# A change to a kernel

A Trainium2 kernel in raw Bass. Each change is traced through the code before it is run; then its result is given, and at the end why.

## The inputs

The reference program's inputs, by name, type and shape:

~~~text
x: float32 [1, 2048, 256]
ctx_1024: float32 [1, 1601, 256]
mask_BxSxS2_ik1: int32 [1, 2048, 1601]
L0_attn_wq: float32 [256, 256]
L0_attn_w_down: float32 [256, 128]
L0_attn_wk_up: float32 [128, 256]
L0_attn_wv_up: float32 [128, 256]
L0_attn_wo: float32 [256, 256]
L0_xattn_Wq: float32 [1024, 256]
L0_xattn_bq: float32 [1024]
L0_xattn_Wk: float32 [1024, 256]
L0_xattn_bk: float32 [1024]
L0_xattn_Wv: float32 [1024, 256]
L0_xattn_bv: float32 [1024]
L0_xattn_Wo: float32 [256, 1024]
L0_xattn_bo: float32 [256]
L0_ffn_weight: float32 [256, 256]
L0_ffn_ln_gamma: float32 [256]
L0_ffn_ln_beta: float32 [256]
~~~

## The kernel

This version passes the check below. Parts that the changes do not touch are left out, as marked.

~~~python
from contextlib import ExitStack
import concourse.bass as bass
from concourse import mybir
F32 = mybir.dt.float32
BF16 = mybir.dt.bfloat16
I32 = mybir.dt.int32
U32 = mybir.dt.uint32
ALU = mybir.AluOpType
ACT = mybir.ActivationFunctionType
AX_X = mybir.AxisListType.X
ReduceOp = bass.bass_isa.ReduceOp
P = 128
T, E = 2048, 256
EC = E // P
H, D = 16, 16
HALF = D // 2
TILES = T // P
BLK = 512
NB = T // BLK
TPB = BLK // P
PAGE = 64
G = 4
NG = H // G
VW = D + 1
LN_EPS = 1e-5
ATTN_SCALE = float(D) ** -0.5
Q_PIECES = [0, 0, 0, 1, 1, 2]
K_PIECES = [0, 1, 2, 0, 1, 0]
TERM_ROWS = D * len(Q_PIECES)
SHIFT_ROWS = 2
SHIFTED = TERM_ROWS + SHIFT_ROWS
STACK = SHIFTED + TPB
S2 = 1601
S2_TILES = -(-S2 // P)
S2_TAIL = S2 - (S2_TILES - 1) * P
DH = 1024
HC = DH // P
X_SCALE = float(DH) ** -0.5
X_FILL = -(2.0 ** 15) / X_SCALE
QB, FFN_EPS, FFN_LN_EPS = 128.0, 1e-5, 1e-3
def banks(psum, first, n=1):
    return psum[:, first * BLK:(first + n) * BLK]
def load_stack(dma, io, q_rows, k_rows, b, loaded):
    row = H * BLK
    d = [io["pieces"][s, b] for s in range(2)]
    for n, rows in ((0, 3), (1, 2), (2, 1)):
        at = sum(D * Q_PIECES.count(m) for m in range(n))
        src = bass.AP(d[0].tensor, d[0].offset + n * D * row, [[0, rows], [row, D], [1, row]])
        dma.dma_start(q_rows[at:at + D * rows, :, :].rearrange("p h t -> p (h t)"), src).then_inc(loaded, 16)
    for at, rows in ((0, 3), (3, 2), (5, 1)):
        src = bass.AP(d[1].tensor, d[1].offset, [[row, D * rows], [1, row]])
        dst = k_rows[D * at:D * (at + rows), :, :].rearrange("p h t -> p (h t)")
        dma.dma_start(dst, src).then_inc(loaded, 16)
def copies(order_of, n):
    return [j for j, m in enumerate(order_of) if m == n]
PLACED = [16 * 2 * (Q_PIECES.count(n) + K_PIECES.count(n)) for n in range(3)]
def load_extra_rows(dma, io, q_rows, k_rows, loaded):
    for name, rows in (("q_extra", q_rows), ("k_extra", k_rows)):
        table = io[name]
        src = bass.AP(table.tensor, 0, [[BLK, STACK - TERM_ROWS], [0, H], [1, BLK]]).bitcast(BF16)
        dma.dma_start(rows[TERM_ROWS:STACK, :, :], src).then_inc(loaded, 16)
def front_views(q_stacks):
    room = (("cw_q", HC, E + 1), ("wo", EC, E), ("b_k", HC, 1), ("b_v", HC, 1), ("cw_o", 5, E)), \
           (("cw_k", HC, E), ("cw_v", HC, E)), \
           (("ctx_t", EC, S2), ("cw_o_rest", HC - 5, E))
    views = {}
    for stack, names in zip(q_stacks, room):
        flat, at = stack[:, :, :].rearrange("p h t -> p (h t)").bitcast(F32), 0
        for name, chunks, width in names:
            views[name] = flat[:, at:at + chunks * width].rearrange("p (c e) -> p c e", c=chunks)
            at += chunks * width
    return views
TURN_LAG = 3
AHEAD = [(10, 10), (14, 14), (18, 18), (24, 24)]
def max_units(b):
    units = [[(h, r, c, BLK, 0)] for c in range(b) for r in range(TPB) for h in range(G)]
    for r in range(TPB):
        keys = P * (r + 1)
        per = BLK // keys
        per = per if G % per == 0 else 1
        units += [[(h + n, r, b, keys, n * keys) for n in range(per)] for h in range(0, G, per)]
    return units
def self_attention(nc, ctx, io, keep, psum):
    def sb(name, shape, dt=F32):
        return ctx.enter_context(nc.sbuf_tensor(name, shape, dt))
    def sem(name):
        return ctx.enter_context(nc.semaphore(name))
    x, ident, v_all, attn = keep["x"], keep["ident"], keep["v_all"], keep["attn"]
    q_stack, k_stack = keep["q_stack"], keep["k_stack"]
    v_group = sb("v_group", [P, TILES, G, VW])
    probs = sb("probs", [P, 2, G, BLK])
# ... lines 92 to 96 left out
    def whole(tile):
        return tile[:, :, :].rearrange("p h t -> p (h t)")
    half = 4 * BLK
    rot, rest = (whole(q_stack[2]).bitcast(F32)[:, n * half:(n + 1) * half].rearrange("p (u t) -> p u t", u=4)
                 for n in range(2))
    prod_a, prod_b = (whole(q_stack[3]).bitcast(F32)[:, n * half:(n + 1) * half].rearrange("p (u t) -> p u t", u=4)
                      for n in range(2))
    piece = [whole((k_stack[2], k_stack[2], k_stack[3])[n])[:, n % 2 * 2 * half:(n % 2 + 1) * 2 * half]
             .rearrange("p (r u t) -> p r u t", r=2, u=4) for n in range(3)]
    xn_t = whole(k_stack[3]).bitcast(F32)[:, half:2 * half].rearrange("p (r c t) -> p r c t", r=2, c=EC)
    cos, sin = (probs[:, n, :, :] for n in range(2))
    room = out_t[:, :, :].rearrange("p g t -> p (g t)")
# ... lines 109 to 123 left out
    o_bank = banks(psum, 4)
    m_bank = [banks(psum, n) for n in (5, 6, 7)]
    x_loaded = [sem(f"x_loaded{b}") for b in range(NB)]
    ident_loaded = sem("ident_loaded")
    w_loaded = sem("w_loaded")
    rope_loaded = [sem(f"rope_loaded{b}") for b in range(NB)]
    const_ready = sem("const_ready")
    stats_done = sem("stats_done")
    mv_done = sem("mv_done")
    var_done = sem("var_done")
    rstd_done = sem("rstd_done")
    xn_ready = sem("xn_ready")
    xt_ready = sem("xt_ready")
    xt_copied = sem("xt_copied")
    lat_ready = sem("lat_ready")
    lat_copied = sem("lat_copied")
    v_ready = sem("v_ready")
    v_copied = sem("v_copied")
    qk_ready = sem("qk_ready")
    prod_done = sem("prod_done")
    rot_done = sem("rot_done")
    rest_done = sem("rest_done")
    piece_done = [sem(f"piece_done{n}") for n in range(3)]
    piece_sent = [sem(f"piece_sent{n}") for n in range(3)]
    placed = [[sem(f"placed{b}_{n}") for n in range(3)] for b in range(2)]
    stack_loaded = [sem(f"stack_loaded{b}") for b in range(2, NB)]
    extra_loaded = [sem(f"extra_loaded{b}") for b in range(NB)]
    o_cleared = sem("o_cleared")
    m_ready = sem("m_ready")
    m_read = sem("m_read")
    neg_max_done = sem("neg_max_done")
    shift_done = sem("shift_done")
    shift_sent = sem("shift_sent")
    prefetched = sem("prefetched")
    s_ready = sem("s_ready")
    exp_done = sem("exp_done")
    v_staged = sem("v_staged")
    pv_done = sem("pv_done")
    o_copied = sem("o_copied")
    o_turned = sem("o_turned")
    rsum_done = sem("rsum_done")
    out_done = sem("out_done")
    units = [max_units(b) for b in range(NB)]
    steps = [TPB * (b + 1) for b in range(NB)]
    order = [(b, g) for b in range(NB) for g in range(NG)]
    stream = []
    for k, (b, _) in enumerate(order):
        stream += [("unit", k, n) for n in range(len(units[b]))]
        if k:
            stream.insert(len(stream) - len(units[b]) + TURN_LAG, ("turn", k - 1, 0))
    stream.append(("turn", len(order) - 1, 0))
    def cut(k):
        if k + 2 >= len(order):
            return len(stream)
        b, g = order[k + 2]
        return stream.index(("unit", k + 2, 0)) + AHEAD[b][min(g, 1)] + 1
    parts = [stream[:cut(-1)]]
    for k, (b, g) in enumerate(order):
        part = stream[cut(k - 1):cut(k)]
        done = {NG - 2: [k - 2, k - 1] + ([k - 3] if b else []), NG - 1: [k - 1]}.get(g, [])
        for n, kk in enumerate(sorted(done)):
            part.insert(len(part) * (n + 2) // (len(done) + 2), ("out", kk, 0))
        parts.append(part)
    parts.append([("out", len(order) - 1, 0)])
    starts = [sum(len(p) for p in parts[:n]) for n in range(len(parts))]
    part_banks = [[1 if n == len(p) - 1 and n % 3 == 0 else n % 3 for n in range(len(p))] for p in parts]
    bank_of = sum(part_banks, [])
    def since(n, at):
        at += starts[n]
        return next((d for d in range(1, at + 1) if bank_of[at - d] == bank_of[at]), None)
    LOOPED = NG - 2
    def entries_of(b, g):
        static = isinstance(g, int)
        k = b * NG + (g if static else 0)
        for at, (what, kk, n) in enumerate(parts[k + 1]):
            if static:
                yield what, *order[kk], n, starts[k + 1] + at, since(k + 1, at), m_bank[part_banks[k + 1][at]]
            else:
                nearest = min(since(k + 1 + i, at) for i in range(LOOPED))
                yield (what, b, g + (kk - k), n, g * len(parts[k + 1]) + (starts[k + 1] + at), nearest,
                       m_bank[part_banks[k + 1][at]])
    def s_base(b, g):
        return g * steps[b] + NG * sum(steps[:b])
    def index(b, g):
        return g + NG * b
    def first_col(b, s):
        return max(0, s - TPB * b) * P
    def following(b, g):
        if not isinstance(g, int) or g + 1 < NG:
            return b, g + 1
        return (b + 1, 0) if b + 1 < NB else None
    def chunks_before(b, g):
        return g * (b + 1) + NG * sum(range(b + 1))
    def groups(engine, b, body):
        with engine.Fori(0, LOOPED) as g:
            body(b, g)
        for g in range(LOOPED, NG):
            body(b, g)
    with nc.Block() as block:
        @block.sync
        def _(sp):
            x_tiles = io["x"].rearrange("(t p) e -> p t e", p=P)
            for tb in range(NB):
                tiles = slice(tb * TPB, (tb + 1) * TPB)
                sp.dma_start(x[:, tiles, :], x_tiles[:, tiles, :]).then_inc(x_loaded[tb], 16)
                if tb == 0:
                    sp.dma_start(ident[:, :], io["ident"]).then_inc(ident_loaded, 16)
            for b in range(2):
                load_extra_rows(sp, io, q_stack[b], k_stack[b], extra_loaded[b])
            for tb in range(2):
                for n in range(3):
                    for u in range(4):
                        sp.wait_ge(piece_done[n], tb * 4 + u + 1)
                        stack, order_of = ((q_stack, Q_PIECES), (k_stack, K_PIECES))[u // 2]
                        for j in copies(order_of, n):
                            row = D * j + HALF * (u % 2)
                            sp.dma_start(stack[tb][row:row + HALF, :, :], piece[n][:, tb % 2, u, :])\
                                .then_inc(placed[tb][n], 16)
            for tb in range(2, NB):
                for n in range(3):
                    for s in range(2):
                        sp.wait_ge(piece_done[n], tb * 4 + 2 * s + 2)
                        sp.dma_start(io["pieces"][s, tb, n].rearrange("u p t -> p u t"),
                                     piece[n][:, tb % 2, 2 * s:2 * s + 2, :]).then_inc(piece_sent[n], 16)
            for n in range(3):
                sp.wait_ge(placed[1][n], PLACED[n])
                sp.wait_ge(piece_sent[n], 32 * (NB - 2))
            sp.wait_ge(prod_done, 8 * NB)
            sp.wait_ge(v_ready, 2 * NB)
            for b in range(2, NB):
                load_extra_rows(sp, io, q_stack[b], k_stack[b], extra_loaded[b])
                load_stack(sp, io, q_stack[b], k_stack[b], b, stack_loaded[b - 2])
            def prefetch():
                into = front_views(keep["q_stack"])
                for name, source, first, last in (("wo", "wo", 0, EC), ("cw_q", "Wq", 0, HC), ("cw_k", "Wk", 0, HC),
                                                  ("cw_v", "Wv", 0, HC), ("cw_o", "WoT", 0, 5),
                                                  ("cw_o_rest", "WoT", 5, HC)):
                    src = io[source].rearrange("(c p) e -> p c e", p=P)[:, first:last, :]
                    sp.dma_start(into[name][:, :, 0:E], src).then_inc(prefetched, 16)
                sp.dma_start(into["ctx_t"], io["ctxT"].rearrange("(c p) s -> p c s", p=P)).then_inc(prefetched, 16)
                with nc.allow_non_contiguous_dma(reason="bias vectors by partition"):
                    for name, source in (("cw_q", "bq"), ("b_k", "bk"), ("b_v", "bv")):
                        src = io[source].rearrange("(c p o) -> p c o", p=P, o=1)
                        dst = into[name][:, :, E:E + 1] if name == "cw_q" else into[name]
                        sp.dma_start(dst, src).then_inc(prefetched, 16)
            sp.wait_ge(pv_done, s_base(NB - 1, 0))
            sp.wait_ge(shift_sent, 16 * SHIFT_ROWS * (NG * (NB - 1) + 2))
            prefetch()
            sp.wait_ge(shift_sent, 16 * SHIFT_ROWS * NG * NB)
            sp.wait_ge(prefetched, 16 * 10)
        @block.gpsimd
        def _(pool):
            nc.gpsimd.memset(minus_half[:, :], -0.5).then_inc(const_ready, 1)
            nc.gpsimd.memset(eps[:, :], LN_EPS).then_inc(const_ready, 1)
            nc.gpsimd.memset(v_all[:, :, :, D:VW], 1.0).then_inc(const_ready, 1)
            pool.wait_ge(const_ready, 3)
            def norm(tb):
                tiles = slice(tb * TPB, (tb + 1) * TPB)
                pool.wait_ge(mv_done, tb * TPB + TPB)
                nc.gpsimd.tensor_tensor(var[:, tiles], mv[:, tiles, 1], eps[:, :], ALU.add).then_inc(var_done, 1)
                pool.wait_ge(var_done, tb + 1)
                nc.gpsimd.tensor_tensor(rstd[:, tiles], var[:, tiles], minus_half[:, :], ALU.pow)\
                    .then_inc(rstd_done, 1)
            def rotate(tb):
                for u in range(4):
                    pool.wait_ge(prod_done, tb * 8 + 2 * u + 2)
                    if tb:
                        pool.wait_ge(piece_done[0], (tb - 1) * 4 + u + 1)
                        pool.wait_ge(rest_done, (tb - 1) * 4 + u + 1)
                    op = ALU.add if u % 2 else ALU.subtract
                    nc.gpsimd.tensor_tensor(rot[:, u, :], prod_a[:, u, :], prod_b[:, u, :], op).then_inc(rot_done, 1)
            def last_piece(tb):
                if tb >= 2:
                    pool.wait_ge(placed[tb - 2][2], PLACED[2])
                for u in range(4):
                    pool.wait_ge(rest_done, tb * 4 + u + 1)
                    pool.wait_ge(piece_done[1], tb * 4 + u + 1)
                    nc.gpsimd.tensor_tensor(piece[2][:, tb % 2, u, :], rest[:, u, :], piece[1][:, tb % 2, u, :],
                                            ALU.subtract).then_inc(piece_done[2], 1)
            for tb in range(NB):
                norm(tb)
            for tb in range(NB):
                rotate(tb)
                last_piece(tb)
            def stage(b, g, c):
                nc.gpsimd.tensor_copy(v_group[:, c * TPB:(c + 1) * TPB, :, :],
                                      v_all[:, c * TPB:(c + 1) * TPB, bass.ds(g * G, G), :]).then_inc(v_staged, 1)
            pool.wait_ge(v_copied, 2 * NB)
            for b in range(NB):
                for c in range(b + 1):
                    if 0 < b and c < b:
                        pool.wait_ge(pv_done, s_base(b, 0) - steps[b - 1] + (c + 1) * TPB)
                    stage(b, 0, c)
                with pool.Fori(1, NG) as g:
                    for c in range(b + 1):
                        pool.wait_ge(pv_done, s_base(b, g) + ((c + 1) * TPB - steps[b]))
                        stage(b, g, c)
        @block.vector
        def _(dve):
            def measure(tb):
                for k in range(TPB):
                    nc.vector.bn_stats(out=stats[:, tb * TPB + k, :], in_=x[:, tb * TPB + k, :])\
                        .then_inc(stats_done, 1)
                dve.wait_ge(stats_done, tb * TPB + TPB)
                for k in range(TPB):
                    nc.vector.bn_aggr(out=mv[:, tb * TPB + k, :], in_=stats[:, tb * TPB + k, :]).then_inc(mv_done, 1)
            def norm(tb):
                dve.wait_ge(rstd_done, tb + 1)
                for k in range(TPB):
                    t = tb * TPB + k
                    nc.vector.tensor_scalar(xn[:, t, :], x[:, t, :], mv[:, t, 0:1], rstd[:, t:t + 1],
                                            ALU.subtract, ALU.mult).then_inc(xn_ready, 1)
            def turn_by_angle(tb, s):
                dve.wait_ge(qk_ready, tb * 2 + s + 1)
                even, odd = qk_bank[s]
                for u, a, b in ((2 * s, cos, sin), (2 * s + 1, sin, cos)):
                    if tb:
                        dve.wait_ge(rot_done, (tb - 1) * 4 + u + 1)
                    nc.vector.tensor_tensor(prod_a[:, u, :], even, a[:, tb, :], ALU.mult).then_inc(prod_done, 1)
                    nc.vector.tensor_tensor(prod_b[:, u, :], odd, b[:, tb, :], ALU.mult).then_inc(prod_done, 1)
            def remainder(tb):
                for u in range(4):
                    if tb:
                        dve.wait_ge(piece_done[2], (tb - 1) * 4 + u + 1)
                    dve.wait_ge(piece_done[0], tb * 4 + u + 1)
                    nc.vector.tensor_tensor(rest[:, u, :], rot[:, u, :], piece[0][:, tb % 2, u, :],
                                            ALU.subtract).then_inc(rest_done, 1)
            for tb in range(NB):
# ... lines 352 to 361 left out
            def maxima(entries):
                for what, b, g, n, at, _, bank in entries:
                    dve.wait_ge(m_ready, at + 1)
                    if what == "unit":
                        if n == 0:
                            dve.wait_ge(neg_max_done, index(b, g))
                        unit = units[b][n]
                        h, r, c, keys, _ = unit[0]
                        m = len(unit)
                        src = bank[:, 0:m * keys].rearrange("p (m k) -> p m k", m=m)
                        nc.vector.tensor_reduce(part_max[:, h:h + m, r, c:c + 1], src, axis=AX_X,
                                                op=ALU.max).then_inc(m_read, 1)
                        if n == len(units[b]) - 1:
                            dve.wait_ge(m_read, at + 1)
                            nc.vector.tensor_reduce(neg_max[:, :], part_max[:, :, :, 0:b + 1], axis=AX_X, op=ALU.max,
                                                    negate=True).then_inc(neg_max_done, 1)
                    elif what == "turn":
                        dve.wait_ge(shift_sent, index(b, g) * 16 * SHIFT_ROWS)
                        rows = bank[0:G * TPB, 0:P]
                        nc.vector.tensor_copy(shift[:, 0, :], rows).then_inc(shift_done, 1)
                        dve.wait_ge(shift_done, index(b, g) * 2 + 1)
                        nc.vector.tensor_tensor(shift[:, 1, :], rows, shift[:, 0, :],
                                                ALU.subtract).then_inc(shift_done, 1)
                        dve.wait_ge(shift_done, index(b, g) * 2 + 2)
                        dve.sem_inc(m_read, 1)
                    else:
                        if index(b, g):
                            dve.wait_ge(out_done, index(b, g))
                        view = bank.rearrange("p (r h w) -> p r h w", r=TPB, h=G)
                        nc.vector.reciprocal(rsum[:, :, :], view[:, :, :, D]).then_inc(rsum_done, 1)
                        dve.wait_ge(rsum_done, index(b, g) + 1)
                        dst = attn[:, TPB * b:TPB * (b + 1), g * G * D:(g + 1) * G * D]
                        nc.vector.tensor_tensor(dst.rearrange("p r (h d) -> p r h d", h=G), view[:, :, :, 0:D],
                                                rsum[:, :, :].unsqueeze(3).to_broadcast([P, TPB, G, D]),
                                                ALU.mult).then_inc(out_done, 1)
                        dve.wait_ge(out_done, index(b, g) + 1)
                        dve.sem_inc(m_read, 1)
# ... lines 399 to 403 left out
        def _(act):
# ... lines 405 to 408 left out
            for tb in range(NB):
                for name, tile in (("cos", cos), ("sin", sin)):
                    src = bass.AP(io[name].tensor, tb * BLK, [[T, HALF], [0, H], [1, BLK]])
                    nc.scalar.dma_start(tile[:, tb, :], src).then_inc(rope_loaded[tb], 16)
            def take(tb):
                for c in range(EC):
                    act.wait_ge(xt_ready, tb * EC + c + 1)
                    if tb >= 2:
                        act.wait_ge(qk_ready, (tb - 2) * 2 + 1)
                        act.wait_ge(lat_ready, tb - 1)
                    nc.scalar.activation(xn_t[:, tb % 2, c, :], x_bank[c], ACT.Copy).then_inc(xt_copied, 1)
            def latent(tb):
                act.wait_ge(lat_ready, tb + 1)
                if tb:
                    act.wait_ge(qk_ready, tb * 2)
                    act.wait_ge(v_ready, tb * 2)
                nc.scalar.activation(lat_t, lat_bank, ACT.Copy).then_inc(lat_copied, 1)
            def values(tb, k):
                act.wait_ge(v_ready, tb * 2 + k + 1)
                src = v_bank[k].rearrange("p (n h d) -> p n h d", n=2, h=H)
                first = tb * TPB + 2 * k
                nc.scalar.activation(v_all[:, first:first + 2, :, 0:D], src, ACT.Copy).then_inc(v_copied, 1)
            def cut(tb, n, u):
                src, made = ((rot, rot_done), (rest, rest_done))[n]
                if tb >= 2 and u == 0:
                    act.wait_ge(placed[tb - 2][n], PLACED[n])
                act.wait_ge(made, tb * 4 + u + 1)
                nc.scalar.activation(piece[n][:, tb % 2, u, :], src[:, u, :], ACT.Copy).then_inc(piece_done[n], 1)
            take(0)
            latent(0)
            for tb in range(NB):
                if tb + 1 < NB:
                    take(tb + 1)
                cut(tb, 0, 0)
                values(tb, 0)
                cut(tb, 0, 1)
                values(tb, 1)
                cut(tb, 0, 2)
                if tb + 1 < NB:
                    latent(tb + 1)
                cut(tb, 0, 3)
                for u in range(4):
                    cut(tb, 1, u)
            def send_shift(b, g):
                act.wait_ge(shift_done, index(b, g) * 2 + 2)
                for n in range(SHIFT_ROWS):
                    dst = q_stack[b][TERM_ROWS + n:TERM_ROWS + n + 1, bass.ds(g * G, G), :]
                    nc.scalar.dma_start(dst, shift[:, n, :]).then_inc(shift_sent, 16)
            def step(b, g, s):
                n = s_base(b, g) + s
                col = first_col(b, s)
                if not isinstance(n, int) or n >= 2:
                    act.wait_ge(pv_done, n - 1)
                for h in range(G):
                    act.wait_ge(s_ready, n * G + h + 1)
                    nc.scalar.activation(probs[:, s % 2, h, col:BLK], s_bank[h][:, col:BLK], ACT.Exp,
                                         scale=ATTN_SCALE).then_inc(exp_done, 1)
            def group(b, g):
                late = isinstance(g, int) and g >= (NG - 2 if b == NB - 1 else NG - 1)
                for s in range(1, steps[b]):
                    if s == steps[b] - 2 and not late:
# ... lines 470 to 484 left out
        def _(pe):
            def turn(tb):
                pe.wait_ge(xn_ready, tb * TPB + TPB)
                if tb:
                    pe.wait_ge(xt_copied, tb * EC)
                for c in range(EC):
                    for k in range(TPB):
                        last = nc.tensor.transpose(x_bank[c][:, k * P:(k + 1) * P],
                                                   xn[:, tb * TPB + k, c * P:(c + 1) * P], ident[:, :])
                    last.then_inc(xt_ready, 1)
            def queries(tb):
                pe.wait_ge(xt_copied, tb * EC + EC)
                if tb:
                    pe.wait_ge(prod_done, tb * 8 - 4)
                for n in range(2):
                    for c in range(EC):
                        last = nc.tensor.matmul(qk_bank[0][n], w_q[:, c, n * P:(n + 1) * P],
                                                xn_t[:, tb % 2, c, :], start=c == 0, stop=c == EC - 1)
                last.then_inc(qk_ready, 1)
            def latents(tb):
                if tb:
                    pe.wait_ge(v_copied, tb * 2 - 1)
                for c in range(EC):
                    last = nc.tensor.matmul(lat_bank, w_lat[:, c, :], xn_t[:, tb % 2, c, :],
                                            start=c == 0, stop=c == EC - 1)
                last.then_inc(lat_ready, 1)
            def keys(tb):
                pe.wait_ge(lat_copied, tb + 1)
                if tb:
                    pe.wait_ge(prod_done, tb * 8)
                for n in range(2):
                    last = nc.tensor.matmul(qk_bank[1][n], w_k[:, n * P:(n + 1) * P],
                                            lat_t, start=True, stop=True)
                last.then_inc(qk_ready, 1)
            def values(tb):
                if tb:
                    pe.wait_ge(v_copied, tb * 2)
                for k in range(TPB):
                    last = nc.tensor.matmul(v_bank[k // 2][:, (k % 2) * E:(k % 2 + 1) * E],
                                            lat_t[:, k * P:(k + 1) * P], w_v, start=True, stop=True)
                    if k % 2:
                        last.then_inc(v_ready, 1)
            def maxima(entries):
                for what, b, g, n, at, since_last, bank in entries:
                    if since_last is not None:
                        pe.wait_ge(m_read, at + (1 - since_last))
                    if what == "unit":
                        for h, r, c, keys, col in units[b][n]:
                            out = bank[:, col:col + keys]
                            rows = STACK if c == b else TERM_ROWS
                            last = nc.tensor.matmul(out, q_stack[b][0:rows, g * G + h, r * P:(r + 1) * P],
                                                    k_stack[c][0:rows, g * G + h, 0:keys], start=True, stop=True)
                        last.then_inc(m_ready, 1)
                    elif what == "turn":
                        pe.wait_ge(neg_max_done, index(b, g) + 1)
                        nc.tensor.transpose(bank[0:G * TPB, 0:P], neg_max[:, :], ident[:, :]).then_inc(m_ready, 1)
                    else:
                        pe.wait_ge(o_copied, index(b, g) + 1)
                        for r in range(TPB):
                            last = nc.tensor.transpose(bank[:, r * P:(r + 1) * P], out_t[:, g, r * P:(r + 1) * P],
                                                       ident[:, :])
                        last.then_inc(m_ready, 1)
                        pe.wait_ge(m_ready, at + 1)
                        pe.sem_inc(o_turned, 1)
            def scores(b, g, s, h):
                n = s_base(b, g) + s
                col = first_col(b, s)
                if not isinstance(n, int) or n:
                    pe.wait_ge(exp_done, (n - 1) * G + h + 1)
                rows = STACK if s >= TPB * b else SHIFTED
                nc.tensor.matmul(s_bank[h][:, col:BLK],
                                 k_stack[s // TPB][0:rows, g * G + h, (s % TPB) * P:(s % TPB + 1) * P],
                                 q_stack[b][0:rows, g * G + h, col:BLK], start=True, stop=True).then_inc(s_ready, 1)
            def weigh(b, g, s):
                n = s_base(b, g) + s
                col = first_col(b, s)
                pe.wait_ge(exp_done, n * G + G)
                if s % TPB == 0:
                    pe.wait_ge(v_staged, chunks_before(b, g) + s // TPB + 1)
                if s == 0:
                    pe.wait_ge(o_copied, index(b, g))
                for h in range(G):
                    last = nc.tensor.matmul(o_bank[32 * h:32 * h + VW, col:BLK], v_group[:, s, h, :],
                                            probs[:, s % 2, h, col:BLK], start=s == 0, stop=s == steps[b] - 1)
                last.then_inc(pv_done, 1)
            def group(b, g):
                entries = list(entries_of(b, g))
                pairs = [((b, g), s) for s in range(1, steps[b])]
                if following(b, g):
                    pairs.append((following(b, g), 0))
                weights = [BLK - first_col(where[0], s) for where, s in pairs]
                done = 0
                for i, (where, s) in enumerate(pairs):
                    if s == 0:
                        due = max([done] + [n + 1 for n, e in enumerate(entries) if e[0] == "turn"])
                        maxima(entries[done:due])
                        done = due
                        pe.wait_ge(shift_sent, (index(*where) + 1) * 16 * SHIFT_ROWS)
                    for h in range(G):
                        scores(*where, s, h)
                        due = len(entries) * (sum(weights[:i]) + weights[i] * (h + 1) / (G + 1)) // sum(weights)
                        maxima(entries[done:int(due)])
                        done = max(done, int(due))
                    weigh(b, g, s - 1 if s else steps[b] - 1)
                    due = len(entries) * sum(weights[:i + 1]) // sum(weights)
                    maxima(entries[done:due])
                    done = max(done, due)
                if not following(b, g):
                    weigh(b, g, steps[b] - 1)
            pe.wait_ge(ident_loaded, 16)
            pe.wait_ge(w_loaded, 64)
            turn(0)
            queries(0)
            latents(0)
            for tb in range(NB):
                if tb + 1 < NB:
                    turn(tb + 1)
                keys(tb)
                values(tb)
                if tb + 1 < NB:
                    latents(tb + 1)
                    queries(tb + 1)
            pe.wait_ge(o_cleared, 1)
            pe.wait_ge(v_copied, 2 * NB)
            def stack_in(b):
                pe.wait_ge(extra_loaded[b], 32)
                if b >= 2:
                    pe.wait_ge(stack_loaded[b - 2], 96)
                else:
                    for n in range(3):
                        pe.wait_ge(placed[b][n], PLACED[n])
            stack_in(0)
            maxima(entries_of(0, -1))
            pe.wait_ge(shift_sent, 16 * SHIFT_ROWS)
            for h in range(G):
                scores(0, 0, 0, h)
            for b in range(NB):
                if b + 1 < NB:
                    stack_in(b + 1)
                groups(pe, b, group)
            maxima(entries_of(NB, 0))
def fold(nc, ctx, io, keep, psum):
    def sb(name, shape, dt=F32):
        return ctx.enter_context(nc.sbuf_tensor(name, shape, dt))
    def sem(name):
        return ctx.enter_context(nc.semaphore(name))
    x, attn, ident = keep["x"], keep["attn"], keep["ident"]
    ctx_t, w_qk, bias_c, v_out = keep["ctx_t"], keep["w_qk"], keep["bias_c"], keep["v_out"]
    x2_t, row_fill, w_tern = keep["x2_t"], keep["row_fill"], keep["w_tern"]
    front = front_views(keep["q_stack"])
    wo, cw_q, cw_k, cw_v = (front[name] for name in ("wo", "cw_q", "cw_k", "cw_v"))
    cw_o = [front["cw_o"][:, e, :] if e < 5 else front["cw_o_rest"][:, e - 5, :] for e in range(HC)]
    b_k, b_v = front["b_k"][:, :, 0], front["b_v"][:, :, 0]
    b_o = sb("b_o", [P, E])
    w_vo = sb("w_vo", [P, EC, E])
# ... lines 640 to 687 left out
    V_FIRST = 7
    JOBS = V_FIRST + -(-S2_TILES // 2)
    ORDER = [("turn", 0), ("job", 0), ("output", 0), ("job", 1), ("turn", 1), ("job", 2), ("output", 1),
             ("norm", 0), ("turn", 2), ("job", 3), ("output", 2), ("norm", 1), ("turn", 3), ("job", 4),
             ("output", 3), ("norm", 2), ("job", 5), ("job", 6), ("job", 7), ("norm", 3)]
    ORDER += [("job", n) for n in range(V_FIRST + 1, JOBS)]
    def v_tiles(n):
        return range(2 * (n - V_FIRST), min(2 * (n - V_FIRST) + 2, S2_TILES))
    def keys_of(j):
        return P if j < S2_TILES - 1 else S2_TAIL
    with nc.Block() as block:
        @block.sync
        def _(sp):
            sp.dma_start(b_o[:, :], bass.AP(io["bo"].tensor, 0, [[0, P], [1, E]])).then_inc(b_o_loaded, 16)
            sp.dma_start(ffn_w[:, :, :], io["ffn_w"].rearrange("(c p) e -> p c e", p=P)).then_inc(ffn_w_loaded, 16)
        @block.gpsimd
        def _(pool):
# ... lines 705 to 707 left out
            def stage(tb):
                pool.wait_ge(a_ready, tb * EC)
                nc.gpsimd.tensor_copy(attn_s[:, :, :], attn[:, bass.ds(tb * TPB, TPB), :]).then_inc(staged, 1)
            def norm(tb):
                pool.wait_ge(mv_done, tb * TPB + TPB)
# ... lines 713 to 716 left out
                pool.wait_ge(xn_ready, tb * TPB + TPB)
                tiles = x[:, bass.ds(tb * TPB, TPB), :]
                bias = row_b[:, :].unsqueeze(1).to_broadcast([P, TPB, E])
                nc.gpsimd.tensor_tensor(tiles, tiles, bias, ALU.add).then_inc(bias_added, 1)
# ... lines 721 to 728 left out
        def _(dve):
            def add(tb):
                for k in range(2):
                    dve.wait_ge(y_ready, tb * 2 + k + 1)
                    tiles = x[:, bass.ds(tb * TPB + 2 * k, 2), :]
                    nc.vector.tensor_tensor(tiles, y_bank[k].rearrange("p (t e) -> p t e", t=2), tiles,
                                            ALU.add).then_inc(x_added, 1)
            def norm(tb):
# ... lines 737 to 756 left out
                dve.wait_ge(dot_done, tb * TPB + TPB)
                nc.vector.tensor_scalar(row_fill[:, bass.ds(tb * TPB, TPB)], dots[:, :], -1.0, X_FILL,
                                        ALU.mult, ALU.add).then_inc(fill_done, 1)
            dve.wait_ge(w_ready, 1)
# ... lines 761 to 784 left out
        def _(act):
            def take(n):
                act.wait_ge(w_ready, n + 1)
                bank = w_bank[n % 2]
                if n < V_FIRST:
                    dst = {2: w_qk[:, 0, :], 3: w_qk[:, 1, :], 4: w_vo[:, 0, :], 5: w_vo[:, 1, :],
                           6: bias_c[:, :]}[n]
                    last = nc.scalar.activation(dst, bank[:, 0:EC if n == 6 else E], ACT.Copy)
                else:
                    for m, j in enumerate(v_tiles(n)):
                        rows = keys_of(j)
                        last = nc.scalar.activation(v_out[0:rows, j, :], bank[0:rows, m * E:(m + 1) * E], ACT.Copy)
                last.then_inc(w_copied, 1)
            def turn_attn(tb):
                act.wait_ge(y_ready, tb * 2)
                for c in range(EC):
                    act.wait_ge(a_ready, tb * EC + c + 1)
                    nc.scalar.activation(attn_t[:, c, :], a_bank[c], ACT.Copy).then_inc(a_copied, 1)
            def turn_norm(tb):
                for c in range(EC):
                    act.wait_ge(n_ready, tb * EC + c + 1)
                    nc.scalar.activation(x2_t[:, c, tb, :], n_bank[c], ACT.Copy).then_inc(n_copied, 1)
            steps = {"turn": turn_attn, "norm": turn_norm, "job": lambda n: take(n) if n >= 2 else None,
                     "output": lambda tb: None}
            for what, n in ORDER:
                steps[what](n)
        @block.tensor
        def _(pe):
            def product(out, left, right, chunks):
                for e in range(chunks):
                    last = nc.tensor.matmul(out, left(e), right(e), start=e == 0, stop=e == chunks - 1)
                return last
            def job(n):
# ... lines 818 to 834 left out
                elif n == 6:
                    for c in range(EC):
                        last = product(bank[:, c:c + 1], lambda e: cw_k[:, e, c * P:(c + 1) * P],
                                       lambda e: cw_q[:, e, E:E + 1], HC)
                else:
                    pe.wait_ge(w_copied, 4)
                    for m, j in enumerate(v_tiles(n)):
                        rows = keys_of(j)
                        last = product(bank[0:rows, m * E:(m + 1) * E], lambda e: ctx_t[:, e, j * P:j * P + rows],
                                       lambda e: w_vo[:, e, :], EC)
                last.then_inc(w_ready, 1)
            def turn(tb):
                pe.wait_ge(staged, tb + 1)
                pe.wait_ge(a_copied, tb * EC)
                for c in range(EC):
                    for k in range(TPB):
                        last = nc.tensor.transpose(a_bank[c][:, k * P:(k + 1) * P], attn_s[:, k, c * P:(c + 1) * P],
                                                   ident[:, :])
                    last.then_inc(a_ready, 1)
# ... lines 854 to 863 left out
            def normed(tb):
                pe.wait_ge(xn_ready, tb * TPB + TPB)
                pe.wait_ge(n_copied, tb * EC)
                for c in range(EC):
                    for k in range(TPB):
                        last = nc.tensor.transpose(n_bank[c][:, k * P:(k + 1) * P], xn[:, k, c * P:(c + 1) * P],
                                                   ident[:, :])
                    last.then_inc(n_ready, 1)
            steps = {"turn": turn, "output": output, "norm": normed, "job": job}
            for what, n in ORDER:
                steps[what](n)
def cross(nc, ctx, io, keep, psum):
    def sb(name, shape, dt=F32):
        return ctx.enter_context(nc.sbuf_tensor(name, shape, dt))
    def sem(name):
        return ctx.enter_context(nc.semaphore(name))
# ... lines 880 to 905 left out
    CHUNKS = [(c * TPB, min(TPB, S2_TILES - c * TPB)) for c in range(-(-S2_TILES // TPB))]
    NCH = len(CHUNKS)
# ... lines 908 to 938 left out
    POOL_STEPS = 7
    PAIRS = TILES // 2
    def pairs(engine, body, first=None):
        with engine.Fori(0, PAIRS - 1) as k:
            for h in range(2):
                body(2 * k + h, h, False)
        for h in range(2):
            body(2 * (PAIRS - 1) + h, h, h == 1)
    with nc.Block() as block:
        @block.sync
        def _(sp):
            sp.dma_start(gamma[:, :], bass.AP(io["gamma"].tensor, 0, [[0, P], [1, E]])).then_inc(rows_loaded, 16)
            sp.dma_start(beta[:, :], bass.AP(io["beta"].tensor, 0, [[0, P], [1, E]])).then_inc(rows_loaded, 16)
            masks = io["mask"].rearrange("(t p) s -> t p s", p=P)
            for h in range(2):
                sp.dma_start(mask[:, h, :], masks[h]).then_inc(mask_loaded[h], 16)
            with sp.Fori(0, PAIRS - 1) as k:
                for h in range(2):
                    sp.wait_ge(e_taken, 2 * k + h + 1)
                    sp.dma_start(mask[:, h, :], masks[2 * k + (h + 2)]).then_inc(mask_loaded[h], 16)
        @block.gpsimd
        def _(pool):
            nc.gpsimd.memset(zeros[:, :], 0.0).then_inc(set_done, 1)
            for n, value in enumerate((LN_EPS, FFN_LN_EPS, -0.5)):
                nc.gpsimd.memset(consts[:, n:n + 1], value).then_inc(set_done, 1)
            pool.wait_ge(set_done, 4)
            def body(i, h, last):
                if not last:
                    pool.wait_ge(t_ready, i * NCH)
                    nc.gpsimd.tensor_tensor(e[:, 1 - h, :], zeros[:, :],
                                            row_fill[:, bass.ds(i + 1, 1)].to_broadcast([P, S2]),
                                            ALU.add).then_inc(filled, 1)
                pool.wait_ge(mv_done, i + 1)
# ... lines 972 to 988 left out
                pool.wait_ge(zg_done, i + 1)
                nc.gpsimd.tensor_tensor(x3[:, bass.ds(i, 1), :].rearrange("p o e -> p (o e)"), zg[:, :], beta[:, :], ALU.add).then_inc(xn3_done, 1)
            pool.wait_ge(rows_loaded, 32)
            nc.gpsimd.tensor_tensor(e[:, 0, :], zeros[:, :], row_fill[:, 0:1].to_broadcast([P, S2]),
# ... lines 993 to 996 left out
        def _(dve):
            def take(i, h):
                dve.wait_ge(mask_loaded[h], (i - h) * 8 + 16)
                dve.wait_ge(filled, i + 1)
                dve.wait_ge(e_ready, i + 1)
                dve.sem_inc(waits_met, 1)
                nc.vector.copy_predicated(e[:, h, :], mask[:, h, :], e_bank).then_inc(e_taken, 1)
                dve.wait_ge(e_taken, i + 1)
                nc.vector.tensor_reduce(neg[:, h:h + 1], e[:, h, :], axis=AX_X, op=ALU.max).then_inc(max_done, 1)
                dve.wait_ge(max_done, 2 * i + 1)
                nc.vector.tensor_scalar(neg[:, h:h + 1], neg[:, h:h + 1], -X_SCALE, None,
                                        ALU.mult).then_inc(max_done, 1)
            def body(i, h, last):
                for n, (j, m) in enumerate(CHUNKS):
                    if n % 2:
                        rows = P if n < NCH - 1 else S2_TAIL
                        dve.wait_ge(y_ready, i)
                        dve.wait_ge(t_ready, i * NCH + n + 1)
                        nc.vector.tensor_copy(p_t[0:rows, j:j + m, :].rearrange("p j q -> p (j q)"),
                                              t_bank[n % 3][0:rows, 0:m * P]).then_inc(t_copied_v, 1)
                if not last:
                    take(i + 1, 1 - h)
# ... lines 1019 to 1035 left out
                dve.wait_ge(xn3_done, i + 1)
                nc.vector.tensor_reduce(abs_max[:, bass.ds(i, 1)], x3[:, i, :], axis=AX_X, op=ALU.max,
                                        apply_absolute_value=True).then_inc(abs_done, 1)
            take(0, 0)
# ... lines 1040 to 1042 left out
            def prepare(i, h):
                act.wait_ge(qc_ready, i + 1)
                for c in range(EC):
                    nc.scalar.activation(qc_t[:, h, c, :], q_bank[:, c * P:(c + 1) * P], ACT.Identity,
                                         bias=bias_c[:, c:c + 1]).then_inc(qc_copied, 1)
            def exponential(i, h):
                act.wait_ge(max_done, 2 * i + 2)
                nc.scalar.activation(e[:, h, :], e[:, h, :], ACT.Exp, scale=X_SCALE, bias=neg[:, h:h + 1],
                                     accum_out=esum[:, h:h + 1]).then_inc(exp_done, 1)
# ... lines 1052 to 1126 left out
def feed(nc, ctx, io, keep, psum):
    def sb(name, shape, dt=F32):
        return ctx.enter_context(nc.sbuf_tensor(name, shape, dt))
    def sem(name):
        return ctx.enter_context(nc.semaphore(name))
# ... lines 1132 to 1151 left out
        def _(sp):
            out = io["out"].rearrange("(b t p) e -> b p t e", p=P, t=TPB)
            for tb in range(NB):
                sp.wait_ge(y_added, tb * TPB + TPB)
                sp.dma_start(out[tb], y[:, tb % 2, :, :]).then_inc(y_sent[tb % 2], 16)
            for n in range(2):
                sp.wait_ge(y_sent[n], 16 * NB // 2)
        @block.gpsimd
        def _(pool):
            pool.wait_ge(top_done, 1)
            nc.gpsimd.partition_all_reduce(top_all[:, :], top[:, :], P, ReduceOp.max).then_inc(top_everywhere, 1)
# ... lines 1163 to 1172 left out
            def clip(tb):
                if tb >= 2:
                    dve.wait_ge(y_ready, (tb - 1) * 2)
                dve.wait_ge(scaled_done, tb + 1)
                nc.vector.tensor_scalar(xq_t[:, tb % 2, :, :], scaled[:, tb % 2, :, :], QB - FFN_EPS, FFN_EPS - QB,
                                        ALU.min, ALU.max).then_inc(xq_done, 1)
            def add(tb):
                if tb >= 2:
                    dve.wait_ge(y_sent[tb % 2], tb // 2 * 16)
                for k in range(TPB):
                    dve.wait_ge(y_ready, tb * 2 + k // 2 + 1)
                    nc.vector.scalar_tensor_tensor(out=y[:, tb % 2, k, :], in0=y_bank[tb % 2][k // 2][:, (k % 2) * E:(k % 2 + 1) * E],
                                                   scalar=back[:, :], in1=x[:, tb * TPB + k, :],
                                                   op0=ALU.mult, op1=ALU.add).then_inc(y_added, 1)
# ... lines 1187 to 1192 left out
        def _(act):
            act.wait_ge(factor_done, 4)
            for tb in range(NB):
                if tb >= 2:
                    act.wait_ge(xq_done, tb - 1)
                nc.scalar.activation(scaled[:, tb % 2, :, :], x3_t[:, :, tb, :], ACT.Copy,
                                     scale=to_q[:, :]).then_inc(scaled_done, 1)
# ... lines 1200 to 1212 left out
def build(nc, io):
    with ExitStack() as outer:
        def sb(name, shape, dt=F32):
            return outer.enter_context(nc.sbuf_tensor(name, shape, dt))
        psum = outer.enter_context(nc.psum_tensor("psum", [P, 8 * BLK], F32))
        keep = {"x": sb("x_sb", [P, TILES, E]), "ident": sb("ident", [P, P])}
        with ExitStack() as own:
            def sbo(name, shape, dt=F32):
                return own.enter_context(nc.sbuf_tensor(name, shape, dt))
            keep["attn"] = sbo("attn", [P, TILES, E])
            first_stacks = [sbo(f"q_stack{b}", [P, H, BLK], BF16) for b in range(NB - 1)]
            with ExitStack() as early:
                def sbe(name, shape, dt=F32):
                    return early.enter_context(nc.sbuf_tensor(name, shape, dt))
# ... lines 1227 to 1249 left out
def rope_tables():
    import numpy as np
    inv = 1.0 / 10000.0 ** (np.arange(0, D, 2, dtype=np.float32) / D)
    ang = np.outer(np.arange(T, dtype=np.float32), inv)
    return (np.ascontiguousarray(np.cos(ang).astype(np.float32).T),
            np.ascontiguousarray(np.sin(ang).astype(np.float32).T))
def even_then_odd(w):
    import numpy as np
    w = np.asarray(w)
    return w.reshape(w.shape[0], H, HALF, 2).transpose(0, 3, 2, 1).reshape(w.shape)
def extra_rows():
    import numpy as np
    ones, big = 0x3F80, 0xF149
    q, k = np.zeros((STACK - TERM_ROWS, BLK), np.uint16), np.zeros((STACK - TERM_ROWS, BLK), np.uint16)
    k[:SHIFT_ROWS] = ones
    for r in range(TPB):
        q[SHIFT_ROWS + r, r * P:r * P + PAGE] = ones
        k[SHIFT_ROWS + r, r * P + PAGE:(r + 1) * P] = big
    return q, k
def kernel(x, ctx_1024, mask_BxSxS2_ik1, L0_attn_wq, L0_attn_w_down, L0_attn_wk_up, L0_attn_wv_up, L0_attn_wo,
# ... lines 1270 to 1288 left out
    io = {name: nc.dram_tensor("in_" + name, a.shape, mybir.dt.from_np(a.dtype), kind="ExternalInput").ap()
          for name, a in arrays.items()}
    io["pieces"] = nc.dram_tensor("pieces", (2, NB, 3, 2, P, BLK), BF16, kind="Internal").ap()
    io["out"] = nc.dram_tensor("out", (T, E), F32, kind="ExternalOutput").ap()
# ... lines 1293 to 1296 left out
~~~

## The check

Each version is built for the chip and then run in the instruction-level simulator with its race detector on. The run must end, and the outputs must be finite and agree with the reference within bounds. A version can fail by a data race, a semaphore race, a deadlock, NaN or inf, wrong values, a read of memory that it has not written, or a refusal by the build. The simulator fills memory that was never written with NaN and refuses most reads of bytes that still belong to an earlier tile.

## Change 1, to the kernel above

~~~diff
--- before.py
+++ after.py
@@ -26,7 +26,8 @@
 ATTN_SCALE = float(D) ** -0.5
 Q_PIECES = [0, 0, 0, 1, 1, 2]
 K_PIECES = [0, 1, 2, 0, 1, 0]
-TERM_ROWS = D * len(Q_PIECES)
+COPIES = len(Q_PIECES)
+TERM_ROWS = D * COPIES
 SHIFT_ROWS = 2
 SHIFTED = TERM_ROWS + SHIFT_ROWS
 STACK = SHIFTED + TPB
@@ -40,20 +41,15 @@
 QB, FFN_EPS, FFN_LN_EPS = 128.0, 1e-5, 1e-3
 def banks(psum, first, n=1):
     return psum[:, first * BLK:(first + n) * BLK]
-def load_stack(dma, io, q_rows, k_rows, b, loaded):
+def load_piece(dma, io, rows, s, b, n, loaded):
     row = H * BLK
-    d = [io["pieces"][s, b] for s in range(2)]
-    for n, rows in ((0, 3), (1, 2), (2, 1)):
-        at = sum(D * Q_PIECES.count(m) for m in range(n))
-        src = bass.AP(d[0].tensor, d[0].offset + n * D * row, [[0, rows], [row, D], [1, row]])
-        dma.dma_start(q_rows[at:at + D * rows, :, :].rearrange("p h t -> p (h t)"), src).then_inc(loaded, 16)
-    for at, rows in ((0, 3), (3, 2), (5, 1)):
-        src = bass.AP(d[1].tensor, d[1].offset, [[row, D * rows], [1, row]])
-        dst = k_rows[D * at:D * (at + rows), :, :].rearrange("p h t -> p (h t)")
+    piece = io["pieces"][s, b, n]
+    for j in copies((Q_PIECES, K_PIECES)[s], n):
+        src = bass.AP(piece.tensor, piece.offset, [[row, D], [1, row]])
+        dst = rows[j:TERM_ROWS:COPIES, :, :].rearrange("p h t -> p (h t)")
         dma.dma_start(dst, src).then_inc(loaded, 16)
 def copies(order_of, n):
     return [j for j, m in enumerate(order_of) if m == n]
-PLACED = [16 * 2 * (Q_PIECES.count(n) + K_PIECES.count(n)) for n in range(3)]
 def load_extra_rows(dma, io, q_rows, k_rows, loaded):
     for name, rows in (("q_extra", q_rows), ("k_extra", k_rows)):
         table = io[name]
@@ -145,8 +141,7 @@
     rest_done = sem("rest_done")
     piece_done = [sem(f"piece_done{n}") for n in range(3)]
     piece_sent = [sem(f"piece_sent{n}") for n in range(3)]
-    placed = [[sem(f"placed{b}_{n}") for n in range(3)] for b in range(2)]
-    stack_loaded = [sem(f"stack_loaded{b}") for b in range(2, NB)]
+    stack_loaded = [sem(f"stack_loaded{b}") for b in range(NB)]
     extra_loaded = [sem(f"extra_loaded{b}") for b in range(NB)]
     o_cleared = sem("o_cleared")
     m_ready = sem("m_ready")
@@ -230,29 +225,32 @@
                     sp.dma_start(ident[:, :], io["ident"]).then_inc(ident_loaded, 16)
             for b in range(2):
                 load_extra_rows(sp, io, q_stack[b], k_stack[b], extra_loaded[b])
+            def send(tb, n):
+                for s in range(2):
+                    sp.wait_ge(piece_done[n], tb * 4 + 2 * s + 2)
+                    sp.dma_start(io["pieces"][s, tb, n].rearrange("u p t -> p u t"),
+                                 piece[n][:, tb % 2, 2 * s:2 * s + 2, :]).then_inc(piece_sent[n], 16)
+            def load(tb, n):
+                sp.wait_ge(piece_sent[n], 32 * (tb + 1))
+                for s, stack in enumerate((q_stack, k_stack)):
+                    load_piece(sp, io, stack[tb], s, tb, n, stack_loaded[tb])
             for tb in range(2):
-                for n in range(3):
-                    for u in range(4):
-                        sp.wait_ge(piece_done[n], tb * 4 + u + 1)
-                        stack, order_of = ((q_stack, Q_PIECES), (k_stack, K_PIECES))[u // 2]
-                        for j in copies(order_of, n):
-                            row = D * j + HALF * (u % 2)
-                            sp.dma_start(stack[tb][row:row + HALF, :, :], piece[n][:, tb % 2, u, :])\
-                                .then_inc(placed[tb][n], 16)
+                send(tb, 0)
+                send(tb, 1)
+                load(tb, 0)
+                send(tb, 2)
+                load(tb, 1)
+                load(tb, 2)
             for tb in range(2, NB):
                 for n in range(3):
-                    for s in range(2):
-                        sp.wait_ge(piece_done[n], tb * 4 + 2 * s + 2)
-                        sp.dma_start(io["pieces"][s, tb, n].rearrange("u p t -> p u t"),
-                                     piece[n][:, tb % 2, 2 * s:2 * s + 2, :]).then_inc(piece_sent[n], 16)
-            for n in range(3):
-                sp.wait_ge(placed[1][n], PLACED[n])
-                sp.wait_ge(piece_sent[n], 32 * (NB - 2))
+                    send(tb, n)
             sp.wait_ge(prod_done, 8 * NB)
             sp.wait_ge(v_ready, 2 * NB)
             for b in range(2, NB):
                 load_extra_rows(sp, io, q_stack[b], k_stack[b], extra_loaded[b])
-                load_stack(sp, io, q_stack[b], k_stack[b], b, stack_loaded[b - 2])
+                for n in range(3):
+                    sp.wait_ge(piece_sent[n], 32 * NB)
+                    load(b, n)
             def prefetch():
                 into = front_views(keep["q_stack"])
                 for name, source, first, last in (("wo", "wo", 0, EC), ("cw_q", "Wq", 0, HC), ("cw_k", "Wk", 0, HC),
@@ -294,7 +292,7 @@
                     nc.gpsimd.tensor_tensor(rot[:, u, :], prod_a[:, u, :], prod_b[:, u, :], op).then_inc(rot_done, 1)
             def last_piece(tb):
                 if tb >= 2:
-                    pool.wait_ge(placed[tb - 2][2], PLACED[2])
+                    pool.wait_ge(piece_sent[2], 32 * (tb - 1))
                 for u in range(4):
                     pool.wait_ge(rest_done, tb * 4 + u + 1)
                     pool.wait_ge(piece_done[1], tb * 4 + u + 1)
@@ -431,7 +429,7 @@
             def cut(tb, n, u):
                 src, made = ((rot, rot_done), (rest, rest_done))[n]
                 if tb >= 2 and u == 0:
-                    act.wait_ge(placed[tb - 2][n], PLACED[n])
+                    act.wait_ge(piece_sent[n], 32 * (tb - 1))
                 act.wait_ge(made, tb * 4 + u + 1)
                 nc.scalar.activation(piece[n][:, tb % 2, u, :], src[:, u, :], ACT.Copy).then_inc(piece_done[n], 1)
             take(0)
@@ -592,8 +590,8 @@
                 if not following(b, g):
                     weigh(b, g, steps[b] - 1)
             pe.wait_ge(ident_loaded, 16)
+            turn(0)
             pe.wait_ge(w_loaded, 64)
-            turn(0)
             queries(0)
             latents(0)
             for tb in range(NB):
@@ -608,11 +606,7 @@
             pe.wait_ge(v_copied, 2 * NB)
             def stack_in(b):
                 pe.wait_ge(extra_loaded[b], 32)
-                if b >= 2:
-                    pe.wait_ge(stack_loaded[b - 2], 96)
-                else:
-                    for n in range(3):
-                        pe.wait_ge(placed[b][n], PLACED[n])
+                pe.wait_ge(stack_loaded[b], 16 * 2 * COPIES)
             stack_in(0)
             maxima(entries_of(0, -1))
             pe.wait_ge(shift_sent, 16 * SHIFT_ROWS)
~~~

### Trace

1. The diff, hunk by hunk.
   - `COPIES = 6` is added; `TERM_ROWS` stays 96.
   - `load_stack` becomes `load_piece`: one DMA per copy, to rows `j:TERM_ROWS:COPIES`. `PLACED` goes.
   - `placed` goes; `stack_loaded` now has NB entries.
   - The SP block gets `send` and `load`. All four blocks pass through DRAM `pieces`, and the trailing loop of waits before the loads for b >= 2 is removed.
   - Pool `last_piece` and ACT `cut` wait on `piece_sent` instead of `placed`.
   - PE: `turn(0)` moves above the wait on `w_loaded`; `stack_in` waits for `16 * 2 * COPIES`.

2. Row layout. Copy j of dimension d moves from row 16j+d to row 6d+j, for j = 0..5 and d = 0..15. Row j=5, d=15 is 95, the last below `TERM_ROWS`. Both stacks use the same map, so the contraction over 96 rows pairs `Q_PIECES[j]` with `K_PIECES[j]` as before. Blocks 0 and 1 are no longer placed directly, so no block mixes the two layouts. The extra rows 96..101 are untouched. In `dst` the leading dim steps six partitions and the later one stays in the row; the Trainium skill's DMA page warns against later dims that step partitions, and this one does not.

3. DRAM source. `pieces[s, b, n]` is (2, 128, 512), 131072 elements. `load_piece` reads 16 rows of 8192, also 131072. With p = half*16 + h, flat order u, p, t is d, h, t. The view covers exactly the written bytes in the expected order.

4. Counts. Per block, `load` issues 3+2+1 copies for q and 3+2+1 for k, which is 12 DMAs and 192 increments; `stack_in` waits for 16*2*6 = 192. Each `send(tb, n)` adds 32 to `piece_sent[n]`, so four blocks give 128. The two numbers agree.

5. DRAM write then read, blocks 0 and 1. `load(0, 0)` waits `piece_sent[0] >= 32`, and only send(0, 0) has been issued on that semaphore. load(0, 1) and load(0, 2) follow the same form before any send of tb=1. At tb=1 the value is 64, again with no later send issued. Could a later send's increments fill the count? No: sends for tb=2 come after every `load(1, n)` wait.

6. Slot reuse by producers. Slot tb%2 is rewritten at tb=2 after ACT's `piece_sent[n] >= 32`, and at tb=3 after >= 64. Those values can come only from sends 0, and 0 and 1, by step 5. Pool's `last_piece` has the same numbers. The waits removed with `placed` are replaced for these writers.

7. Deadlock. send(0, 2) needs `piece_done[2] >= 4`, which Pool makes from `rest_done` and `piece_done[1]`, neither of which needs SP for tb 0 or 1. At tb=2, ACT needs sends of tb=0, already finished. At tb=3 it needs sends of tb=1, waited for in load(1, n) before SP asks for tb=2. SP never waits on something behind itself. No cycle appears.

8. PE hunk. `turn(0)` reads `xn` after `xn_ready >= 4` and `ident` after `ident_loaded`; no weight is read until `queries(0)`, still behind `w_loaded`. That is closed.

9. The SP tail for b >= 2. The old code waited, before any write into stacks 2 and 3, on `piece_sent[n]` for all sends. The new order is `send(3, 2)`, then `prod_done >= 32`, `v_ready >= 8`, then `load_extra_rows(sp, io, q_stack[2], k_stack[2], ...)`, and only afterwards `sp.wait_ge(piece_sent[n], 32 * NB)`. What lies under those rows? `piece[0]` and `piece[1]` are the two halves of `whole(k_stack[2])`, all 128 partitions. The extra-row DMA writes `k_stack[2][96:102, :, :]`, all 8192 columns, so it overwrites partitions 96..101 of both pieces, slots 0 and 1.

10. Are the reads of those bytes finished? send(2, n) and send(3, n) for n = 0, 1 read `piece[n][:, tb % 2, ...]` on all partitions. The last `piece_sent` value SP has waited for is 64, in `load(1, n)`; sends of tb=2 and 3 carry it from 64 to 128, and nothing before the extra load waits above 64. Waiting on `piece_done[2] >= 16` proves the pieces are computed, not that the DMAs out of them have read. `prod_done` and `v_ready` come from DVE and PE and say nothing of these DMAs either. ACT's and Pool's own waits reach 64 at most.

11. Could the shared SP queue close it? The Trainium skill says a DMA is split over up to 16 engines and that nothing orders DMAs across them, the completion semaphore being the ordering an author has. The send has 128 partitions on its SBUF side while the extra load has six rows, so the latter uses at most six engines; partitions 96..101 need not be served by the same engine in both. The read by send(3, 1) and the write by the extra load stay unordered: a write after read on `k_stack[2]`. If the write lands first, the stored piece holds mask bits or zeros.

12. The remaining writes. `q_stack[2]` extra rows cover `rot` and `rest`; their last readers precede `piece_done[2] >= 16`, waited in the sends. The `load(2, n)` for n = 0 writes `k_stack[2]` rows j::6 across both pieces after only `piece_sent[0] >= 128`, so `piece[1]`'s sends can still be reading: the n=1 wait comes after it. This is a second instance of the same fault. Block 3's extra load follows all three waits, so `piece[2]` in `k_stack[3]` is covered, and `xn_t` and the products are covered by `v_ready` and `prod_done`.

13. Weighing. Layout, counts and the early loads hold. The unordered pair of steps 9 to 11 exists on every schedule, since no semaphore chain joins the sends to the extra load; step 12 repeats it. A detector working from semaphore order should report it before any value is compared. Finite wrong values would be the alternative only if same-queue DMAs counted as ordered. The forecast is a data race on `k_stack[2]` between the outgoing piece DMA and the extra-row load.

Verdict before the run: it fails with a data race (chance of passing: 10 in 100).

### Result

The version failed with a data race.

~~~text
RaceCondition: Single-core race (core 0)
WRITE(k_stack2) without proper synchronization with prior op READ(k_stack2) that updates piece_sent0 to 80, but this WRITE only waited on piece_sent0 >= 64. Both are SDMA packets (numbered per (queue, engine) ring, over the whole run, in the order their producers registered them): prior is packets on HWDGE queue of SP (qSPDynamicHW) engines 0,1,2,3,4,5,6,7,8,9,10,11,12,13,14,15 (#45 on engine 0); current is packets on HWDGE queue of SP (qSPDynamicHW) engines 0,1,2,3,4,5 (#58 on engine 0): the two DMAs spray these bytes over their engines differently (or the simulator does not know which engine [cut]
Prior Instruction I-116 :  SP DMACopy wait:S[piece_done0]>=10 out=[dt.bfloat16@pieces_set+786432:[[512, 128], [65536, 2], [1, 512]]] in=[dt.bfloat16@k_stack2_set:[[8192, 128], [512, 2], [1, 512]]] queue=qSPDynamicHW mode=Copy oob_is_err=True cce_op=AluOpType.bypass single_packet=False ant_dge_precooked=True  update:S[piece_sent0]+=16
Current Instruction I-142 :  SP DMACopy out=[dt.bfloat16@k_stack2_set+786432:[[8192, 6], [512, 16], [1, 512]]] in=[dt.bfloat16@in_k_extra_set:[[512, 6], [0, 16], [1, 512]]] queue=qSPDynamicHW mode=Copy oob_is_err=True cce_op=AluOpType.bypass single_packet=False ant_dge_precooked=True  update:S[extra_loaded2]+=16
~~~

## Trying a fix

Steps 9 and 10 found this fault. The prior READ, I-116, belongs to send(2, 0) and raises `piece_sent0` to 80; the WRITE, I-142 on `extra_loaded2`, had waited only for 64. The engine sentence is cut. All three 128-waits must precede both tail writes, which also mends step 12.

~~~diff
--- before.py
+++ after.py
@@ -232,5 +232,6 @@
                                  piece[n][:, tb % 2, 2 * s:2 * s + 2, :]).then_inc(piece_sent[n], 16)
             def load(tb, n):
-                sp.wait_ge(piece_sent[n], 32 * (tb + 1))
+                if tb < 2:
+                    sp.wait_ge(piece_sent[n], 32 * (tb + 1))
                 for s, stack in enumerate((q_stack, k_stack)):
                     load_piece(sp, io, stack[tb], s, tb, n, stack_loaded[tb])
@@ -245,4 +246,6 @@
                 for n in range(3):
                     send(tb, n)
+            for n in range(3):
+                sp.wait_ge(piece_sent[n], 32 * NB)
             sp.wait_ge(prod_done, 8 * NB)
             sp.wait_ge(v_ready, 2 * NB)
@@ -250,5 +253,4 @@
                 load_extra_rows(sp, io, q_stack[b], k_stack[b], extra_loaded[b])
                 for n in range(3):
-                    sp.wait_ge(piece_sent[n], 32 * NB)
                     load(b, n)
             def prefetch():
~~~

Eight sends of 16 make 128 per semaphore, so every read of the pieces and every DRAM write ends before stacks 2 and 3 are written. The early waits stay. For block 2 the inner wait for 96 goes: the 128-waits cover it. No cycle arises, since the producers need at most 64. The remaining risk is a hidden fault in the strided rows or their values. Chance of passing: 88 in 100.

The patched version passed the check.

The pass bears out the hoisted waits and fits the strided rows; the patched version was not run on a chip. The patch cures the fault. "All three 128-waits must precede both tail writes" is too strong: `piece[2]` lies in `k_stack[3]`, so no write into `k_stack[2]` needs `piece_sent[2]` for reuse. The first version had the same stricter order. No run tested the `if tb < 2` guard alone.

## Why change 1 failed

The deciding rule is in the Trainium skill's DMA page: nothing orders DMAs across engines, and only the full completion count shows that the first has finished. Within one ring a later write does follow an earlier read, but the message says that these two DMAs spray the bytes over their engines differently, so the shared SP queue does not close the pair. Before the change, the loop `sp.wait_ge(piece_sent[n], 32 * (NB - 2))` stood ahead of both writes into the reused stacks. By that page a chip is exposed too: a write could land before the send has read and corrupt stored pieces (not run).

The trace in hindsight. The forecast was right, and steps 9 to 11 decided it. Three side remarks are false. Step 11, "the stored piece holds mask bits or zeros": `k[:SHIFT_ROWS] = ones` puts 0x3F80 on partitions 96 and 97 as well. Step 12, "the products are covered by `v_ready` and `prod_done`": `prod_done` marks their writing; Pool's reads are closed through `rot_done` and `piece_done[0] >= 16`. Step 13, "Finite wrong values would be the alternative only if same-queue DMAs counted as ordered": ordered DMAs would read before the overwrite and give right values. The second fault in step 12, load(2, 0) over `piece[1]`, is real by the printed lines; the patched version removes it with the same hoisted waits.

To carry over. When a wait before DMA writes is moved, check that every write into the reused buffer, including a small extra-row load, is still ordered after the DMAs reading the bytes it overwrites, for every piece sharing that buffer. Unless each such read and write is known to share one ring, waiting for the readers' full completion count gives that order.
